# A change to a kernel

A Trainium2 kernel in raw Bass. Each change is traced through the code before it is run; then its result is given, and at the end why.

## The inputs

From the reference program:

~~~python
kernel_name = 'mk_gnn_resnorm_d1_gnn_r32_bd027d'
_drawn_inputs = setup_inputs
def setup_inputs(seed: int=0):
    np.random.seed(seed)
    _w = jnp.asarray
    def _rec_inputs():
        import jax
        import jax.numpy as jnp
        _gk = jax.random.key(seed)
        x = -0.000202 + 1 * jax.random.normal(jax.random.fold_in(_gk, 1), (50000, 128), jnp.float32)
        _s = jax.random.randint(jax.random.fold_in(_gk, 2), (12500,), 0, 50000, jnp.int32)
        _d = jax.random.randint(jax.random.fold_in(_gk, 3), (12500,), 0, 50000, jnp.int32)
        _loop = jnp.arange(50000, dtype=jnp.int32)
        src = jnp.concatenate([_s, _d, _loop])
        dst = jnp.concatenate([_d, _s, _loop])
        _o = jnp.argsort(dst, stable=True)
        src = src[_o]
        dst = dst[_o]
        return (x, src, dst)
    x, src, dst = _rec_inputs()
    def _L0_gnn_setup():
        import jax, jax.numpy as jnp
        import numpy as np
        NUM_LAYERS = 4
        HIDDEN = 128
        N_NODES = 50000
        N_EDGES = 25000
        def _gru_cell(inp, h, w_ih, w_hh, b_ih, b_hh):
            gi = inp @ w_ih.T + b_ih
            gh = h @ w_hh.T + b_hh
            i_r, i_z, i_n = jnp.split(gi, 3, axis=-1)
            h_r, h_z, h_n = jnp.split(gh, 3, axis=-1)
            r = jax.nn.sigmoid(i_r + h_r)
            z = jax.nn.sigmoid(i_z + h_z)
            n = jnp.tanh(i_n + r * h_n)
            return (1.0 - z) * n + z * h
        key = jax.random.key(seed)
        ks = jax.random.split(key, 8)
        s = 1.0 / np.sqrt(HIDDEN)
        node_embed = jax.random.normal(ks[0], (N_NODES, HIDDEN), dtype=jnp.float32)
        edge_index = jax.random.randint(ks[1], (2, N_EDGES), 0, N_NODES, dtype=jnp.int64)
        weight = jax.random.normal(ks[2], (NUM_LAYERS, HIDDEN, HIDDEN), dtype=jnp.float32) * s
        w_ih = jax.random.normal(ks[3], (3 * HIDDEN, HIDDEN), dtype=jnp.float32) * s
        w_hh = jax.random.normal(ks[4], (3 * HIDDEN, HIDDEN), dtype=jnp.float32) * s
        b_ih = jax.random.normal(ks[5], (3 * HIDDEN,), dtype=jnp.float32) * s
        b_hh = jax.random.normal(ks[6], (3 * HIDDEN,), dtype=jnp.float32) * s
        return {'node_embed': node_embed, 'edge_index': edge_index, 'weight': weight, 'w_ih': w_ih, 'w_hh': w_hh, 'b_ih': b_ih, 'b_hh': b_hh}
    _L0_gnn_all = _L0_gnn_setup()
    _L0_gnn_in = {k: v for k, v in _L0_gnn_all.items() if k in ('weight', 'w_ih', 'w_hh', 'b_ih', 'b_hh')}
    del _L0_gnn_all
    return {'x': x, 'src': src, 'dst': dst, 'L0_gnn_weight': _L0_gnn_in['weight'], 'L0_gnn_w_ih': _L0_gnn_in['w_ih'], 'L0_gnn_w_hh': _L0_gnn_in['w_hh'], 'L0_gnn_b_ih': _L0_gnn_in['b_ih'], 'L0_gnn_b_hh': _L0_gnn_in['b_hh']}
def setup_inputs(seed=0):
    import zlib
    import numpy as np
    out = dict(_drawn_inputs(seed))
    spreads = {}
    factors = {}
    for name, (base, spread) in spreads.items():
        noise = np.random.default_rng([zlib.crc32(name.encode()), seed]).standard_normal(out[name].shape)
        drawn = base * np.exp(spread * noise) if base else spread * noise
        out[name] = jnp.asarray(drawn.astype(out[name].dtype))
    for name, factor in factors.items():
        out[name] = (out[name] * factor).astype(out[name].dtype)
    return out
~~~

## The kernel

This version passes the check below. Parts that the changes do not touch are left out, as marked.

~~~python
from contextlib import ExitStack
import concourse.bass as bass
from concourse import mybir
F32 = mybir.dt.float32
F32R = mybir.dt.float32r
I32 = mybir.dt.int32
U8 = mybir.dt.uint8
ALU = mybir.AluOpType
ACT = mybir.ActivationFunctionType
P = 128
BANK = 512
D = 128
ROWS = 125
SIXTEENTHS = 112
RPP = 4
BLK = ROWS * RPP
CP = ROWS + 1
COLS = RPP * CP
# ... lines 19 to 25 left out
HALF = COLS // 2
RING = 5
UNROLL = 10
# ... lines 29 to 38 left out
ROWLAG = 2
OUTLAG = 9
PRE = 3
# ... lines 42 to 51 left out
def build(nc, x, src, dst, weight, w_ih, w_hh, b_ih, b_hh, out):
    N = x.shape[0]
    E = src.shape[0]
    L = weight.shape[0]
    NB = N // BLK
    GROUPS = NB // UNROLL
    TURNS = NB // RING
# ... lines 59 to 72 left out
    with ctx:
# ... lines 74 to 77 left out
        def sem(name):
            return ctx.enter_context(nc.semaphore(name))
        ident = sb("ident", [P, P])
# ... lines 81 to 90 left out
        bih = sb("bih", [P, 3])
        bhh = sb("bhh", [P, 3])
        bsum = sb("bsum", [P, 3])
# ... lines 94 to 130 left out
        before = sb("before", [CHUNK, CHUNK])
# ... lines 132 to 147 left out
        hT = sb("hT", [P, RING, COLS])
# ... lines 149 to 153 left out
        rg = sb("rg", [P, COLS])
        zg = sb("zg", [P, COLS])
        narg = sb("narg", [P, COLS])
        diff = sb("diff", [P, COLS])
        newT = sb("newT", [P, RING, COLS])
        o_rows = sb("o_rows", [ROWS, RING, RPP * D])
        x_rows = sb("x_rows", [ROWS, RING, RPP * D])
        y_rows = sb("y_rows", [ROWS, UNROLL, RPP * D])
        new_flat = newT[:, :, :].rearrange("p r n -> p (r n)")
# ... lines 163 to 168 left out
        bn = sb("bn", [ROWS, UNROLL, RPP, 6])
        mv = sb("mv", [ROWS, UNROLL, RPP, 4])
        veps = sb("veps", [ROWS, UNROLL, RPP])
        rstd = sb("rstd", [ROWS, UNROLL, RPP])
        nmr = sb("nmr", [ROWS, UNROLL, RPP])
        mhalf = sb("mhalf", [ROWS, RING, RPP])
        pH = ps("pH", BANK)
        pA = ps("pA", 2 * BANK)
        pR = ps("pR", BANK)
        pZ = ps("pZ", BANK)
        pHN = ps("pHN", BANK)
        pIN = ps("pIN", BANK)
        pO = ps("pO", BANK)
        sums_of = pA[:, 0:COLS]
        sel_at = [RPP * sum(hi - lo for lo, hi in SPANS[:j]) for j in range(TILES + 1)]
        def bank_of_rows(l, u):
            return (pO, pH)[u % 2 if l == L - 1 else 0]
        def n_bank(u):
            return (pIN[:, 0:COLS], pA[:, BANK:BANK + COLS])[u % 2]
        def of_rows(cols, j):
            return cols.rearrange("p (k r) -> p k r", k=RPP)[:, :, SPANS[j][0]:SPANS[j][1]]
        def first_sums(j):
            return of_rows((sums_of, n_bank(1), n_bank(0))[j], j)
        def selection(u, j):
            return sel[:, u % 2, sel_at[j]:sel_at[j + 1]].rearrange("p (k r) -> p k r", k=RPP)
# ... lines 194 to 211 left out
        s_store = [sem(f"rows_stored_{u}") for u in range(RING)]
        s_cstore = [sem(f"columns_stored_{u}") for u in range(RING)]
# ... lines 214 to 218 left out
        s_ghi = sem("gathered_high_parts")
        s_glo = sem("gathered_low_parts")
        s_ahi = sem("agg_high_parts")
        s_alo = sem("agg_low_parts")
        s_ghi0 = sem("first_block_gathered_high_parts")
        s_glo0 = sem("first_block_gathered_low_parts")
        s_pA0 = sem("first_block_edges_summed")
# ... lines 226 to 231 stand in the diff
        s_agg = sem("agg_made")
        s_R = sem("r_product")
        s_Z = sem("z_product")
        s_HN = sem("hn_product")
        s_IN = sem("in_product")
        s_r = sem("r_gate")
        s_z = sem("z_gate")
        s_n = sem("n_gate")
        s_t1 = sem("r_times_hn")
        s_t2 = sem("n_argument")
        s_d = sem("h_minus_n")
        s_e = sem("z_times_difference")
        s_new = sem("new_state")
        s_pO = sem("state_transposed_back")
        s_o = sem("rows_ready")
# ... lines 247 to 267 left out
        def blocks(eng, step):
            for u in range(UNROLL):
                step(0, u, u == 0, False)
            with eng.Fori(1, GROUPS - 1) as i:
                for u in range(UNROLL):
                    step(i, u, False, False)
            for u in range(UNROLL):
                step(GROUPS - 1, u, False, u == UNROLL - 1)
        def after(i, u, k=1):
            i, u = i + (u + k) // UNROLL, (u + k) % UNROLL
            return UNROLL * i + u, u, i
        def on_from(l, i, u, k):
            if exists(i, u, k):
                b, v, j = after(i, u, k)
                return l, b, v, j
            if l < L - 1:
                return l + 1, (u + k) % UNROLL, (u + k) % UNROLL, 0
            return None
        def ends(tile):
# ... lines 287 to 292 stand in the diff
            if u % RING != at % RING:
                return None
            first = u - at
            hi, hu = i + first // UNROLL, first % UNROLL
            if isinstance(hi, int) and hi < 0:
                return None
            return slice(hu, hu + RING), turn(hi, hu)
        def exists(i, u, k):
            return not isinstance(i, int) or UNROLL * i + u + k < NB
        def exists_before(i, u, k):
            return not isinstance(i, int) or UNROLL * i + u >= k
# ... lines 304 to 308 left out
        def _(sp):
# ... lines 310 to 317 left out
            sp.dma_start(bih[:, :], b_ih.rearrange("(c o) -> o c", c=3), allow_slow_non_contiguous=True).then_inc(s_w, 16)
            sp.dma_start(bhh[:, :], b_hh.rearrange("(c o) -> o c", c=3), allow_slow_non_contiguous=True).then_inc(s_w, 16)
# ... lines 320 to 327 left out
            def load_columns(l, b, u):
                sp.dma_start(hT[:, u % RING, :], columns_of(columns[l], b)).then_inc(s_load[u % RING], 16)
            def store_columns(l, b, u):
                sp.wait_ge(s_new, l * NB + b + 1)
                sp.nop(nofuse=True)
                sp.dma_start(columns_of(columns[l + 1], b), newT[:, u % RING, :]).then_inc(s_cstore[u % RING], 16)
            def store(l, b, u, in_place=False):
                sp.wait_ge(s_o, l * NB + b + 1)
                sp.nop(nofuse=True)
                to = out if l == L - 1 else states[l + 1]
                for part in PARTS:
                    rows = y_rows[part, u, :] if in_place else o_rows[part, u % RING, :]
                    sp.dma_start(rows_of(to, b)[part, :], rows).then_inc(s_store[u % RING], 16)
            def fast_path():
                for l in range(L):
# ... lines 343 to 350 left out
                    def step(i, u, first, last):
                        b = UNROLL * i + u
# ... lines 353 to 369 left out
                        if l and exists(i, u, RING):
                            sp.wait_ge(s_d, l * NB + b + 1)
# ... lines 372 to 375 left out
                        if l < L - 1 and not exists(i, u, RING):
                            sp.wait_ge(s_d, l * NB + b + 1)
                            sp.wait_ge(s_cstore[u % RING], 16 * (TURNS * l + 1))
# ... lines 379 to 389 left out
                for u in range(RING):
                    sp.wait_ge(s_store[u], 32 * TURNS * L)
                    sp.wait_ge(s_cstore[u], 16 * TURNS * (L - 1))
            def general_path():
                sp.wait_ge(s_pH, PRE)
                for u in range(RING):
                    sp.wait_ge(s_xld[u], 32)
                for l in range(L):
                    if l:
                        sp.wait_ge(s_store[0], 32 * NB * l)
# ... lines 400 to 413 left out
                    def one(b, first):
                        if not (first and l == 0):
                            sp.wait_ge(s_store[0], 32 * (l * NB + b))
# ... lines 417 to 424 left out
                sp.wait_ge(s_store[0], 32 * NB * L)
# ... lines 426 to 432 left out
        def _(pool):
            nc.gpsimd.memset(dst_i[:, EC:EC + 1], N).then_inc(s_const, 1)
            nc.gpsimd.memset(ones[:, :], 1.0).then_inc(s_const, 1)
            nc.gpsimd.memset(ident[:, :], 0.0).then_inc(s_zero, 1)
# ... lines 437 to 463 left out
            def split_h(l, b, u, behind=None, whole=False, ready=1):
                cols = slice(0, COLS if whole or l == L - 1 else HALF)
                pool.wait_ge(s_hhi, l * NB + b + ready)
                if behind is not None:
                    pool.wait_ge(s_e, behind)
                nc.gpsimd.tensor_tensor(h_lo[:, u % RING, cols], hT[:, u % RING, cols], h_hi[:, u % RING, cols].bitcast(F32),
                                        ALU.subtract).then_inc(s_hlo, 1)
# ... lines 471 to 474 left out
            def gather(l, b, u, t, used):
# ... lines 476 to 480 left out
                else:
                    pool.wait_ge(s_idx[u % RING], 16 * (TURNS * l + t))
# ... lines 483 to 493 left out
            def fast_path():
                for l in range(L):
                    def step(i, u, first, last):
                        b = UNROLL * i + u
                        if first and l:
                            for v in range(RING):
                                pool.wait_ge(s_store[v], 32 * TURNS * l)
# ... lines 501 to 505 left out
                        half = half_done(i, u, RING + ROWLAG + 1) if l == L - 1 else None
# ... lines 507 to 544 left out
        def _(pe):
# ... lines 546 to 560 left out
            for l, bank in enumerate((pZ, pHN, pIN, pH)):
# ... lines 562 to 565 left out
            def turn_h(g, u, loaded, loads, start):
                pe.wait_ge(loaded, 16 * loads)
                at_least(s_hhi, g, start)
                for k in range(RPP):
                    last = nc.tensor.transpose(pH[:, k * CP:k * CP + ROWS], x_rows[:, u % RING, k * D:(k + 1) * D],
                                               ident[0:ROWS, 0:ROWS])
                last.then_inc(s_pH, 1)
            pe.wait_ge(s_v, V_WEIGHTS)
            for c in range(PRE):
                turn_h(c, c, s_xld[c % RING], 2, c == 0)
            pe.wait_ge(s_v, V_SLOTS)
            for j in range(TILES):
                nc.tensor.transpose(pA[:, j * NB:(j + 1) * NB], slot_dl[0:NB, j * P:(j + 1) * P], ident[0:NB, 0:NB])
            for j in range(TILES):
                last = nc.tensor.transpose(pA[:, BANK + j * NB:BANK + (j + 1) * NB],
                                           slot_src[0:NB, j * P:(j + 1) * P], ident[0:NB, 0:NB])
# ... lines 582 to 584 left out
            nc.tensor.matmul(pR[0:1, 0:1], checks[0:EP, :], ones[0:EP, 0:1], start=True, stop=True).then_inc(s_flag, 1)
# ... lines 586 to 612 left out
            def products_on_state(l, b, u, start, halves, ready=1):
                g = l * NB + b
                pe.wait_ge(s_hlo, g + ready)
                if halves:
                    pe.wait_ge(s_hlov, g + 1 - PRE)
                at_least(s_r, g, start)
                product(l, u, pR[:, 0:COLS], 0, ("state",), True, False)
                at_least(s_t1, g, start)
                product(l, u, pHN[:, 0:COLS], 2, ("state",)).then_inc(s_HN, 1)
            def sum_first(l, start):
                at_least(s_alo if l == L - 1 else s_agg, l * NB, start)
                if l == L - 1:
                    pe.wait_ge(s_hlo, l * NB + 1)
                    for j in range(TILES):
                        nc.tensor.matmul(first_sums(j), ident_r[:, :], of_rows(h_hi[:, 0, :], j), start=True, stop=False)
                        nc.tensor.matmul(first_sums(j), ident_r[:, :], of_rows(h_lo[:, 0, :], j), start=False, stop=False)
                pe.wait_ge(s_sel, l * NB + 1)
                for j in range(TILES):
                    pe.wait_ge(*of_first(j, s_ghi0, s_ghi, l))
                    nc.tensor.matmul(first_sums(j), g_hi[:, 0, j, :], selection(0, j), start=l < L - 1, stop=False)
                    pe.wait_ge(*of_first(j, s_glo0, s_glo, l))
                    nc.tensor.matmul(first_sums(j), g_lo[:, 0, j, :], selection(0, j), start=False,
                                     stop=True).then_inc(s_pA if ends(j) else s_pA0, 1)
            def r_on_sums(l, b, u):
                pe.wait_ge(s_alo, l * NB + b + 1)
                product(l, u, pR[:, 0:COLS], 0, ("in",), False, True).then_inc(s_R, 1)
            def n_on_sums(l, b, u, reused):
                if reused is not None:
                    pe.wait_ge(s_new, reused)
                product(l, u, n_bank(u), 2, ("in",)).then_inc(s_IN, 1)
            def z_product(l, b, u, start):
                at_least(s_z, l * NB + b, start)
                product(l, u, pZ[:, 0:COLS], 1, ("in", "state")).then_inc(s_Z, 1)
            def z_on_state(l, b, u, start):
                at_least(s_z, l * NB + b, start)
                product(l, u, pZ[:, 0:COLS], 1, ("state",), True, False)
            def z_on_sums(l, u):
                product(l, u, pZ[:, 0:COLS], 1, ("in",), False, True).then_inc(s_Z, 1)
            def turn_back(l, b, u, start, added=None):
                g = l * NB + b
                pe.wait_ge(s_new, g + 1)
                if l == L - 1:
                    if start:
                        pe.wait_ge(s_o, l * NB)
                    elif added is not None:
                        pe.wait_ge(s_y, added)
                else:
                    at_least(s_o, g, start and l == 0)
                bank = bank_of_rows(l, u)
                for k in range(RPP):
                    last = nc.tensor.transpose(bank[0:ROWS, k * D:(k + 1) * D], newT[:, u % RING, k * CP:k * CP + ROWS],
                                               ident[:, :])
                last.then_inc(s_pO, 1)
            def fast_path():
                for l in range(L):
                    def step(i, u, first, last):
                        b = UNROLL * i + u
                        start = first and l == 0
                        if first:
                            if l == 0:
                                turn_h(PRE, PRE, s_xld[PRE % RING], 2, False)
                        ramp = isinstance(i, int) and i == 0 and u < RAMP
                        products_on_state(l, b, u, start, l < L - 1 and (l > 0 or exists_before(i, u, PRE)))
                        if first:
# ... lines 677 to 684 left out
                        elif not ramp and exists(i, u, 2):
                            sum_edges(l, *after(i, u, 2)[:2], False)
                        if first:
# ... lines 688 to 690 left out
                        if ramp and u != 2:
                            nu = 5 if u == 3 else u + 1
                            sum_edges(l, nu, nu, False)
                        if not first:
                            pb, pu, _ = after(i, u, -1)
                            turn_back(l, pb, pu, isinstance(i, int) and pb == 0,
                                      pb - 1 if exists_before(i, u, 3) else None)
# ... lines 698 to 704 stand in the diff
                for l in range(L):
                    def edge_row(r, first):
                        k = l * NCH + r
                        pe.wait_ge(s_ediag, k + 1)
                        nc.tensor.matmul(pZ[0:CHUNK, 0:CHUNK], ones[0:CHUNK, 0:CHUNK], e_diag[:, :],
                                         start=True, stop=True).then_inc(s_ebc, 1)
                        pe.wait_ge(s_ev, 5 * k + 2)
                        pe.wait_ge(s_ego[l], 2 * 16 * (r + 1))
                        nc.tensor.matmul(pHN[0:CHUNK, 0:D], e_same[:, :], e_rows[:, :],
# ... lines 714 to 717 left out
                    def one(b, first):
                        start = first and l == 0
                        turn_h(PRE + l * NB + b, 0, s_load[0], l * NB + b + 1, False)
# ... lines 721 to 723 left out
                        for k in range(RPP):
                            last = nc.tensor.transpose(pA[:, k * CP:k * CP + ROWS], y_rows[:, 1, k * D:(k + 1) * D],
                                                       ident[0:ROWS, 0:ROWS])
                        last.then_inc(s_pA, 1)
                        products_on_state(l, b, 0, start, False, PRE + 1)
# ... lines 729 to 731 left out
                        turn_back(l, b, 0, first, b)
# ... lines 733 to 740 left out
        def _(act):
            act.wait_ge(s_const, 7)
            nc.scalar.copy(ident_r[:, :], ident[:, :]).then_inc(s_identr, 1)
            act.wait_ge(s_wt, 1)
            nc.scalar.copy(wT[:, :, :].rearrange("p l d -> p (l d)"), pH[:, 0:L * D]).then_inc(s_wtc, 1)
            nc.scalar.copy(wihT[:, :], pO[:, 0:3 * D]).then_inc(s_wtc, 1)
            nc.scalar.copy(whh_hi[:, :], pR[:, 0:3 * D]).then_inc(s_wtc, 1)
            for l, bank in enumerate((pZ, pHN, pIN, pH)):
                act.wait_ge(s_wf, l + 1)
                nc.scalar.copy(wf_hi[:, l, :], bank[:, 0:3 * D]).then_inc(s_wfc, 1)
            def copy_turned(g, u):
                act.wait_ge(s_pH, g + 1)
                nc.scalar.copy(hT[:, u % RING, :], pH[:, 0:COLS]).then_inc(s_hT, 1)
                nc.scalar.copy(h_hi[:, u % RING, :], pH[:, 0:COLS]).then_inc(s_hhi, 1)
            for c in range(PRE):
                copy_turned(c, c)
            def high_h(l, b, u, loads):
                if l == 0:
                    copy_turned(b, u)
                else:
                    act.wait_ge(s_load[u % RING], 16 * loads)
                    nc.scalar.copy(h_hi[:, u % RING, :], hT[:, u % RING, :]).then_inc(s_hhi, 1)
            def high_gathered(l, b, u, t):
                act.wait_ge(s_gath[u % RING], 16 * TILES * (TURNS * l + t + 1 if u % RING else (TURNS - 1) * l + t))
                nc.scalar.copy(g_hi[:, u % 2, :, :].rearrange("p j d -> p (j d)"),
                               gath[:, u % RING, :, :].rearrange("p j d -> p (j d)")).then_inc(s_ghi, 1)
            def widen(l, b, u):
# ... lines 768 to 770 left out
                nc.scalar.copy(sel[:, u % 2, :], sel8[:, bass.ds(b, 1), :].rearrange("p o c -> p (o c)")).then_inc(s_sel, 1)
            def high_part(l, b, u, summed=False):
                act.wait_ge(s_pA if summed else s_agg, l * NB + b + 1)
                nc.scalar.copy(a_hi[:, u % RING, :], sums_of if summed else aggT[:, :]).then_inc(s_ahi, 1)
            def first_gathered(l, j):
                act.wait_ge(s_gath0[j], 16 * (l + 1))
                nc.scalar.copy(g_hi[:, 0, j, :], gath[:, 0, j, :]).then_inc(s_ghi if ends(j) else s_ghi0, 1)
            def first_high_part(l, j):
                act.wait_ge(*of_first(j, *((s_pA0, s_pA) if l == L - 1 else (s_agg0, s_agg)), l))
                nc.scalar.copy(of_rows(a_hi[:, 0, :], j),
                               first_sums(j) if l == L - 1 else of_rows(aggT[:, :], j)).then_inc(s_ahi if ends(j) else s_ahi0, 1)
            def r_gate(l, b, u, start):
                g = l * NB + b
                if not start:
                    act.wait_ge(s_t1, g)
                act.wait_ge(s_R, g + 1)
                nc.scalar.activation(rg[:, :], pR[:, 0:COLS], ACT.Sigmoid, bias=bsum[:, 0:1]).then_inc(s_r, 1)
            def n_gate(l, b, u):
                act.wait_ge(s_t2, l * NB + b + 1)
                nc.scalar.activation(n_bank(u), narg[:, :], ACT.Tanh, bias=bih[:, 2:3]).then_inc(s_n, 1)
# ... lines 791 to 796 stand in the diff
                    act.wait_ge(s_store[u % RING], 32 * stored)
                nc.scalar.copy(o_rows[:, u % RING, :], pO[0:ROWS, 0:RPP * D]).then_inc(s_o, 1)
            def normalise(u, stored, shifted, part):
                if part == 0:
                    act.wait_ge(s_store[u % RING], 32 * stored)
                    act.wait_ge(s_nmr, shifted)
                for k in range(part * RPP // 2, (part + 1) * RPP // 2):
                    last = nc.scalar.activation(o_rows[:, u % RING, k * D:(k + 1) * D], y_rows[:, u, k * D:(k + 1) * D],
                                                ACT.Identity, bias=nmr[:, u, k:k + 1], scale=rstd[:, u, k:k + 1])
                if part:
                    last.then_inc(s_o, 1)
            def normalise_in_place(u, shifted, columns):
                act.wait_ge(s_nmr, shifted)
                for k in range(columns):
                    row = y_rows[:, u, k * D:(k + 1) * D]
                    last = nc.scalar.activation(row, row, ACT.Identity, bias=nmr[:, u, k:k + 1], scale=rstd[:, u, k:k + 1])
                last.then_inc(s_o, 1)
            def fast_path():
                for l in range(L):
                    final = l == L - 1
                    lag = OUTLAG if final else 2
                    def earlier(t):
                        return None if l == 0 and isinstance(t, int) and t == 0 else TURNS * l + t
                    def rows(i, u):
                        if not final and exists_before(i, u, lag):
                            pb, pu, pi = after(i, u, -lag)
                            rows_out(l, pb, pu, earlier(turn(pi, pu)))
                    def normal(i, u, part):
                        if final and exists_before(i, u, lag):
                            pb, pu, pi = after(i, u, -lag)
                            normalise(pu, earlier(turn(pi, pu)), turn(pi, pu) + 1, part)
                    def step(i, u, first, last):
                        b = UNROLL * i + u
                        if first:
                            for c in range(2):
                                widen(l, c, c)
                            first_gathered(l, 0)
                            first_gathered(l, 1)
                            first_high_part(l, 0)
                            first_gathered(l, 2)
                            first_high_part(l, 1)
                            first_high_part(l, 2)
# ... lines 839 to 845 stand in the diff
                            rows(i, u)
                            if u == 3:
                                widen(l, 5, 5)
                        coming = on_from(l, i, u, PRE)
                        if coming:
                            nl, nb, nu, ni = coming
                            high_h(nl, nb, nu, TURNS * (nl - 1) + turn(ni, nu) + 1)
                            if nl == l and not ramp:
                                high_gathered(l, nb, nu, turn(ni, nu))
                                if not final:
                                    widen(l, nb, nu)
                        if ramp and u == 0:
                            high_gathered(l, 1, 1, 0)
                        if ramp and u == 1:
                            widen(l, 3, 3)
                        if ramp and u == 2:
                            widen(l, 4, 4)
# ... lines 863 to 876 stand in the diff
                        if ramp and u == 0:
                            high_part(l, 1, 1, final)
                            widen(l, 2, 2)
                        if ramp and u == 1:
                            high_gathered(l, 3, 3, 0)
                        if ramp and u == 3:
                            high_gathered(l, 6, 6, 1)
                            high_part(l, 5, 5, final)
                            widen(l, 6, 6)
                    blocks(act, step)
                    for k in range(lag, 0, -1):
# ... lines 888 to 895 stand in the diff
                    def one(b, first):
                        copy_turned(PRE + l * NB + b, 0)
                        high_part(l, b, 0)
                        r_gate(l, b, 0, first and l == 0)
                        n_gate(l, b, 0)
                        z_gate(l, b, 0)
                        if l < L - 1:
                            rows_out(l, b, 0, None if first and l == 0 else l * NB + b)
# ... lines 904 to 914 left out
        def _(dve):
# ... lines 916 to 921 left out
            n_ = slice(0, NB)
# ... lines 923 to 928 left out
            done(v.scalar_tensor_tensor(onehot[0:EP, :], start_row[0:EP, :], cand[0:EP, 0:1], beyond[0:EP, :],
                                        ALU.is_gt, ALU.subtract))
# ... lines 931 to 933 left out
            for j in range(TILES):
                last = v.tensor_scalar(tmp_c[n_, j, 0:MF], found[:, j, 0:MF], range_start[n_, j:j + 1], None,
                                       ALU.is_lt, ALU.add, accum_out=stat[n_, 4 + j:5 + j])
            done(last)
            done(v.tensor_tensor(stat[n_, 8:8 + TILES], found[:, :, MF], stat[n_, 4:4 + TILES], ALU.add))
            done(v.tensor_scalar(stat[n_, 12:12 + TILES], stat[n_, 8:8 + TILES], -1.0, 0.0, ALU.add, ALU.max))
# ... lines 940 to 942 left out
            done(v.tensor_tensor(wide_a[0:EP, :], dst_i[0:EP, 1:EC + 1], dst_i[0:EP, 0:EC], ALU.subtract))
            done(v.tensor_tensor(wide_b[0:EP, :], src_i[0:EP, :], dst_i[0:EP, 0:EC], ALU.not_equal))
            done(v.scalar_tensor_tensor(wide_c[0:EP, :], wide_a[0:EP, :], 1.0, wide_b[0:EP, :],
                                        ALU.is_equal, ALU.mult, accum_out=sums[0:EP, 0:1]))
            done(v.tensor_scalar(wide_c[0:EP, :], wide_a[0:EP, :], 0.0, None, ALU.is_equal, ALU.add,
                                 accum_out=sums[0:EP, 1:2]))
            done(v.tensor_scalar(wide_c[0:EP, :], wide_a[0:EP, :], 1.0, None, ALU.is_equal, ALU.add,
# ... lines 950 to 952 left out
            for j in range(TILES):
                last = v.tensor_scalar(tmp_a[n_, j, :], win_dst[n_, j, 0:WIN], range_start[n_, j:j + 1], None, ALU.subtract)
            done(last)
            done(v.scalar_tensor_tensor(tmp_c[n_, :, :], tmp_a[n_, :, :], 0.0, tmp_b[n_, :, :], ALU.is_ge, ALU.mult))
            for j in range(TILES):
                last = v.scalar_tensor_tensor(tmp_b[n_, j, :], tmp_a[n_, j, :], float(WIDTHS[j]), tmp_c[n_, j, :],
                                              ALU.is_lt, ALU.mult, accum_out=sums[n_, 4 + j:5 + j])
# ... lines 960 to 1023 left out
            done(v.tensor_copy(flag_i[0:1, 0:1], pR[0:1, 0:1]))
            assert steps[0] == V_FLAG
            def low_gathered(l, b, u):
                dve.wait_ge(s_ghi, l * NB + b + 1)
                v.tensor_tensor(g_lo[:, u % 2, :, :], gath[:, u % RING, :, :], g_hi[:, u % 2, :, :].bitcast(F32),
                                ALU.subtract).then_inc(s_glo, 1)
            def low_h(l, b, u):
                dve.wait_ge(s_hhi, l * NB + b + 1)
                v.tensor_tensor(h_lo[:, u % RING, HALF:COLS], hT[:, u % RING, HALF:COLS],
                                h_hi[:, u % RING, HALF:COLS].bitcast(F32), ALU.subtract).then_inc(s_hlov, 1)
            def low_part(l, b, u, summed=False):
# ... lines 1035 to 1037 left out
                v.tensor_tensor(a_lo[:, u % RING, :], sums_of if summed else aggT[:, :], a_hi[:, u % RING, :].bitcast(F32),
                                ALU.subtract).then_inc(s_alo, 1)
            def aggregate(l, b, u, start=False):
# ... lines 1041 to 1045 left out
                v.tensor_tensor(aggT[:, :], sums_of, hT[:, u % RING, :], ALU.add).then_inc(s_agg, 1)
            def first_low_gathered(l, j):
                dve.wait_ge(*of_first(j, s_ghi0, s_ghi, l))
                v.tensor_tensor(g_lo[:, 0, j, :], gath[:, 0, j, :], g_hi[:, 0, j, :].bitcast(F32),
                                ALU.subtract).then_inc(s_glo if ends(j) else s_glo0, 1)
            def first_aggregate(l, j, start):
# ... lines 1052 to 1055 left out
                v.tensor_tensor(of_rows(aggT[:, :], j), first_sums(j), of_rows(hT[:, 0, :], j),
                                ALU.add).then_inc(s_agg if ends(j) else s_agg0, 1)
            def first_low_part(l, j):
# ... lines 1059 to 1061 left out
                v.tensor_tensor(of_rows(a_lo[:, 0, :], j), first_sums(j) if l == L - 1 else of_rows(aggT[:, :], j),
                                of_rows(a_hi[:, 0, :].bitcast(F32), j), ALU.subtract).then_inc(s_alo if ends(j) else s_alo0, 1)
            def r_times_hn(l, b, u):
                g = l * NB + b
                dve.wait_ge(s_HN, g + 1)
                dve.wait_ge(s_r, g + 1)
                v.scalar_tensor_tensor(narg[:, :], pHN[:, 0:COLS], bhh[:, 2:3], rg[:, :],
                                       ALU.add, ALU.mult).then_inc(s_t1, 1)
            def n_argument(l, b, u):
                g = l * NB + b
                dve.wait_ge(s_IN, g + 1)
                dve.wait_ge(s_t1, g + 1)
                v.tensor_tensor(narg[:, :], n_bank(u), narg[:, :], ALU.add).then_inc(s_t2, 1)
            def difference(l, b, u):
                dve.wait_ge(s_n, l * NB + b + 1)
                v.tensor_tensor(diff[:, :], hT[:, u % RING, :], n_bank(u), ALU.subtract).then_inc(s_d, 1)
            def product(l, b, u):
                g = l * NB + b
                dve.wait_ge(s_z, g + 1)
                dve.wait_ge(s_d, g + 1)
                v.tensor_tensor(diff[:, :], zg[:, :], diff[:, :], ALU.mult).then_inc(s_e, 1)
            def new_state(l, b, u, stored=None, turned=None):
                g = l * NB + b
                if stored is not None:
                    dve.wait_ge(s_cstore[u % RING], 16 * stored)
                if turned is not None:
# ... lines 1088 to 1093 stand in the diff
                if written is not None:
                    dve.wait_ge(s_o, written)
                v.scalar_tensor_tensor(y_rows[:, u, :], x_rows[:, xu, :], 2.0,
                                       bank_of_rows(L - 1, u)[0:ROWS, 0:RPP * D], ALU.mult, ALU.add).then_inc(s_y, 1)
            def row_stats(b, u):
                dve.wait_ge(s_y, b + 1)
                for k in range(RPP):
                    last = v.bn_stats(bn[:, u, k, :], y_rows[:, u, k * D:(k + 1) * D])
                last.then_inc(s_bn, 1)
            def moments(s, k, blocks_done):
                dve.wait_ge(s_bn, blocks_done)
                v.tensor_tensor(mv[:, s, :, 0], bn[:, s, :, 1], bn[:, s, :, 4], ALU.add)
                v.scalar_tensor_tensor(mv[:, s, :, 1], bn[:, s, :, 2], D * EPS, bn[:, s, :, 5], ALU.add, ALU.add)
                v.tensor_tensor(mv[:, s, :, 2], bn[:, s, :, 1], bn[:, s, :, 4], ALU.subtract).then_inc(s_mv, 1)
            def squared_difference(s, k):
                dve.wait_ge(s_mv, 2 * k + 1)
                v.scalar_tensor_tensor(mv[:, s, :, 3], mv[:, s, :, 2], 0.25, mv[:, s, :, 2],
                                       ALU.mult, ALU.mult).then_inc(s_mv, 1)
            def variance(s, k):
                dve.wait_ge(s_mv, 2 * k + 2)
                v.scalar_tensor_tensor(veps[:, s, :], mv[:, s, :, 1], 1.0 / D, mv[:, s, :, 3],
                                       ALU.mult, ALU.add).then_inc(s_eps, 1)
            def shift(s, k):
                dve.wait_ge(s_rstd, k + 1)
                v.scalar_tensor_tensor(nmr[:, s, :], mv[:, s, :, 0], -0.5, rstd[:, s, :],
                                       ALU.mult, ALU.mult).then_inc(s_nmr, 1)
            def fast_path():
                for l in range(L):
                    final = l == L - 1
                    def renew(b, u, i):
                        g = l * NB + b
                        t = turn(i, u)
                        again = not (isinstance(t, int) and t == 0 and l == 0)
                        new_state(l, b, u, (TURNS * l + t if not final else TURNS * l) if again else None,
                                  g - RING + 1 if again else None)
                    def remainder(b, u, i):
                        later = not (isinstance(i, int) and i == 0)
                        residual(b, u, u % RING, TURNS + turn(i, u) + 1, l * NB + b - UNROLL + 1 if later else None)
                    def step(i, u, first, last):
                        b = UNROLL * i + u
                        if first:
# ... lines 1135 to 1139 left out
                            if not final:
# ... lines 1141 to 1143 left out
                            if not final:
                                first_aggregate(l, 1, l == 0)
                            first_low_gathered(l, 2)
                            first_low_part(l, 1)
                            if not final:
                                first_aggregate(l, 2, l == 0)
                            first_low_part(l, 2)
                        added = final and exists_before(i, u, ROWLAG)
                        half = half_done(i, u, RING + ROWLAG) if final else None
                        shifted = half_done(i, u, OUTLAG) if final else None
# ... lines 1154 to 1159 stand in the diff
                        if shifted:
                            shift(*shifted)
                        if not first and not last:
                            renew(*after(i, u, -1))
                        n_argument(l, b, u)
                        if ramp and u == 0:
                            low_gathered(l, 1, 1)
# ... lines 1167 to 1174 left out
                        if not final and summed:
                            aggregate(l, *summed)
                        if half:
                            moments(*half, RING * (half[1] + 1))
# ... lines 1179 to 1183 left out
                        if half:
                            squared_difference(*half)
                        if not ramp and exists(i, u, 3):
                            low_gathered(l, *after(i, u, 3)[:2])
                        coming = on_from(l, i, u, PRE)
                        coming = coming if coming and coming[0] < L - 1 else None
                        if coming and not ramp and not last:
                            low_h(*coming[:3])
                        if summed:
                            low_part(l, *summed, final)
                        if ramp and u == 3 and not final:
# ... lines 1195 to 1198 left out
                        if coming and ramp:
                            low_h(*coming[:3])
                        if half:
                            variance(*half)
                        if ramp and u == 1:
                            low_gathered(l, 3, 3)
                        if ramp and u == 3:
                            low_part(l, 5, 5, final)
# ... lines 1207 to 1210 left out
                        if last:
                            renew(b, u, i)
                            if coming:
                                low_h(*coming[:3])
                    blocks(dve, step)
                    if final:
                        def last_rows(k):
                            u = UNROLL - k
                            dve.wait_ge(s_nmr, turn(GROUPS - 1, u) + (1 if k > LATE else 2))
                            for c in range(RPP // 2, RPP):
                                row = y_rows[:, u, c * D:(c + 1) * D]
                                last = v.tensor_scalar(row, row, rstd[:, u, c:c + 1], nmr[:, u, c:c + 1], ALU.mult, ALU.add)
# ... lines 1223 to 1240 left out
            def general_path():
                dve.wait_ge(s_zero, 7)
                v.memset(pA[:, 0:COLS], 0.0).then_inc(s_clear, 1)
                for l in range(L):
                    def edge_row(r, first):
# ... lines 1246 to 1249 left out
                        v.tensor_scalar(e_diag[:, :], ident[0:CHUNK, 0:CHUNK], e_dstf[:, :], None,
                                        ALU.mult).then_inc(s_ediag, 1)
# ... lines 1252 to 1258 left out
                        v.scalar_tensor_tensor(e_at[:, :], e_dup[:, :], 65536.0, e_dstf[:, :],
                                               ALU.mult, ALU.add).then_inc(s_ev, 1)
                        dve.wait_ge(s_esum, k + 1)
                        v.tensor_tensor(e_new[:, :], pHN[0:CHUNK, 0:D], e_old[:, :], ALU.add).then_inc(s_ev, 1)
# ... lines 1263 to 1306 left out
~~~

## The check

Each version is built for the chip and then run in the instruction-level simulator with its race detector on. The run must end, and the outputs must be finite and agree with the reference within bounds. A version can fail by a data race, a semaphore race, a deadlock, NaN or inf, wrong values, a read of memory that it has not written, or a refusal by the build. The simulator fills memory that was never written with NaN and refuses most reads of bytes that still belong to an earlier tile.

## Change 1, to the kernel above

~~~diff
--- before.py
+++ after.py
@@ -226,6 +226,15 @@
         s_agg0 = sem("first_block_agg_made")
         s_ahi0 = sem("first_block_agg_high_parts")
         s_alo0 = sem("first_block_agg_low_parts")
+        s_r_half = sem("last_block_r_first_half")
+        s_t1_half = sem("last_block_r_times_hn_first_half")
+        s_t2_half = sem("last_block_n_argument_first_half")
+        s_n_half = sem("last_block_n_first_half")
+        s_z_half = sem("last_block_z_first_half")
+        s_d_half = sem("last_block_difference_first_half")
+        s_e_half = sem("last_block_product_first_half")
+        s_new_half = sem("last_block_state_first_half")
+        s_pO_half = sem("last_block_turned_back_first_half")
         s_sel8 = sem("selection_bytes_built")
         s_sel = sem("selection_widened")
         s_pA = sem("edges_summed")
@@ -287,6 +296,14 @@
             return tile == TILES - 1
         def of_first(tile, parts, whole, l):
             return (whole, l * NB + 1) if ends(tile) else (parts, (TILES - 1) * l + tile + 1)
+        def of_half(p, half, whole, l):
+            return (whole, (l + 1) * NB) if p else (half, l + 1)
+        def half_cols(p):
+            return slice(p * HALF, (p + 1) * HALF)
+        def last_n_bank(p):
+            return (pHN, pR)[p][:, half_cols(p)]
+        def last_rows_bank(p):
+            return (pH, pIN)[p][0:ROWS, 0:RPP // 2 * D]
         def turn(i, u):
             return UNROLL // RING * i + u // RING
         def half_done(i, u, at):
@@ -698,7 +715,15 @@
                         if l == 0 and exists(i, u, 4):
                             nb, nu, ni = after(i, u, 4)
                             turn_h(nb, nu, s_xld[nu % RING], 2 * (turn(ni, nu) + 1), False)
-                        if last:
+                        if last and l < L - 1:
+                            for p in range(2):
+                                pe.wait_ge(*of_half(p, s_new_half, s_new, l))
+                                for k in range(RPP // 2):
+                                    c = half_cols(p).start + k * CP
+                                    turned = nc.tensor.transpose(last_rows_bank(p)[:, k * D:(k + 1) * D],
+                                                                 newT[:, u % RING, c:c + ROWS], ident[:, :])
+                                turned.then_inc(s_pO if p else s_pO_half, 1)
+                        elif last:
                             turn_back(l, b, u, False, b - 1)
                     blocks(pe, step)
             def general_path():
@@ -791,6 +816,28 @@
             def z_gate(l, b, u):
                 act.wait_ge(s_Z, l * NB + b + 1)
                 nc.scalar.activation(zg[:, :], pZ[:, 0:COLS], ACT.Sigmoid, bias=bsum[:, 1:2]).then_inc(s_z, 1)
+            def last_r(l, p):
+                if p == 0:
+                    act.wait_ge(s_t1, (l + 1) * NB - 1)
+                    act.wait_ge(s_R, (l + 1) * NB)
+                nc.scalar.activation(rg[:, half_cols(p)], pR[:, half_cols(p)], ACT.Sigmoid,
+                                     bias=bsum[:, 0:1]).then_inc(s_r if p else s_r_half, 1)
+            def last_n(l, p):
+                act.wait_ge(*of_half(p, s_t2_half, s_t2, l))
+                nc.scalar.activation(last_n_bank(p), narg[:, half_cols(p)], ACT.Tanh,
+                                     bias=bih[:, 2:3]).then_inc(s_n if p else s_n_half, 1)
+            def last_z(l, p):
+                if p == 0:
+                    act.wait_ge(s_Z, (l + 1) * NB)
+                nc.scalar.activation(zg[:, half_cols(p)], pZ[:, half_cols(p)], ACT.Sigmoid,
+                                     bias=bsum[:, 1:2]).then_inc(s_z if p else s_z_half, 1)
+            def last_rows_out(l, stored):
+                u = UNROLL - 1
+                act.wait_ge(s_store[u % RING], 32 * stored)
+                for p in range(2):
+                    act.wait_ge(*of_half(p, s_pO_half, s_pO, l))
+                    last = nc.scalar.copy(o_rows[:, u % RING, p * RPP // 2 * D:(p + 1) * RPP // 2 * D], last_rows_bank(p))
+                last.then_inc(s_o, 1)
             def rows_out(l, b, u, stored):
                 act.wait_ge(s_pO, l * NB + b + 1)
                 if stored is not None:
@@ -839,7 +886,12 @@
                         ramp = isinstance(i, int) and i == 0 and u < RAMP
                         if not ramp:
                             rows(i, u)
-                        r_gate(l, b, u, first and l == 0)
+                        halves = last and not final
+                        if halves:
+                            for p in range(2):
+                                last_r(l, p)
+                        else:
+                            r_gate(l, b, u, first and l == 0)
                         if ramp:
                             if u == 1:
                                 high_gathered(l, 2, 2, 0)
@@ -863,14 +915,20 @@
                         if ramp and u == 3:
                             high_gathered(l, 5, 5, 1)
                         normal(i, u, 0)
-                        n_gate(l, b, u)
+                        if halves:
+                            for p in range(2):
+                                last_n(l, p)
+                                last_z(l, p)
+                        else:
+                            n_gate(l, b, u)
                         if ramp and u:
                             high_part(l, *after(i, u, 1)[:2], final)
                         if ramp and u == 2:
                             high_gathered(l, 4, 4, 0)
                         if not ramp and exists(i, u, 2):
                             high_part(l, *after(i, u, 2)[:2], final)
-                        z_gate(l, b, u)
+                        if not halves:
+                            z_gate(l, b, u)
                         if final and not ramp and exists(i, u, 3):
                             widen(l, *after(i, u, 3)[:2])
                         normal(i, u, 1)
@@ -888,8 +946,10 @@
                         pb, pu, pi = after(GROUPS, 0, -k)
                         if final:
                             normalise_in_place(pu, turn(pi, pu) + (1 if k > LATE else 2), RPP if k > RING else RPP // 2)
+                        elif k > 1:
+                            rows_out(l, pb, pu, earlier(turn(pi, pu)))
                         else:
-                            rows_out(l, pb, pu, earlier(turn(pi, pu)))
+                            last_rows_out(l, earlier(turn(pi, pu)))
             def general_path():
                 act.wait_ge(s_hlo, PRE)
                 for l in range(L):
@@ -1088,6 +1148,33 @@
                     dve.wait_ge(s_pO, turned)
                 dve.wait_ge(s_e, g + 1)
                 v.tensor_tensor(newT[:, u % RING, :], diff[:, :], n_bank(u), ALU.add).then_inc(s_new, 1)
+            def last_n_argument(l):
+                dve.wait_ge(s_HN, (l + 1) * NB)
+                for p in range(2):
+                    dve.wait_ge(*of_half(p, s_r_half, s_r, l))
+                    v.scalar_tensor_tensor(narg[:, half_cols(p)], pHN[:, half_cols(p)], bhh[:, 2:3], rg[:, half_cols(p)],
+                                           ALU.add, ALU.mult).then_inc(s_t1 if p else s_t1_half, 1)
+                dve.wait_ge(s_IN, (l + 1) * NB)
+                for p in range(2):
+                    dve.wait_ge(*of_half(p, s_t1_half, s_t1, l))
+                    v.tensor_tensor(narg[:, half_cols(p)], n_bank(UNROLL - 1)[:, half_cols(p)], narg[:, half_cols(p)],
+                                    ALU.add).then_inc(s_t2 if p else s_t2_half, 1)
+            def last_state(l, stored):
+                u = UNROLL - 1
+                for p in range(2):
+                    dve.wait_ge(*of_half(p, s_n_half, s_n, l))
+                    v.tensor_tensor(diff[:, half_cols(p)], hT[:, u % RING, half_cols(p)], last_n_bank(p),
+                                    ALU.subtract).then_inc(s_d if p else s_d_half, 1)
+                    dve.wait_ge(*of_half(p, s_z_half, s_z, l))
+                    dve.wait_ge(*of_half(p, s_d_half, s_d, l))
+                    v.tensor_tensor(diff[:, half_cols(p)], zg[:, half_cols(p)], diff[:, half_cols(p)],
+                                    ALU.mult).then_inc(s_e if p else s_e_half, 1)
+                    if p == 0:
+                        dve.wait_ge(s_cstore[u % RING], 16 * stored)
+                        dve.wait_ge(s_pO, (l + 1) * NB - RING)
+                    dve.wait_ge(*of_half(p, s_e_half, s_e, l))
+                    v.tensor_tensor(newT[:, u % RING, half_cols(p)], diff[:, half_cols(p)], last_n_bank(p),
+                                    ALU.add).then_inc(s_new if p else s_new_half, 1)
             def residual(b, u, xu, loads, written=None):
                 dve.wait_ge(s_pO, (L - 1) * NB + b + 1)
                 dve.wait_ge(s_xld[u % RING], 32 * loads)
@@ -1154,6 +1241,12 @@
                         ramp = isinstance(i, int) and i == 0 and u < RAMP
                         if last:
                             renew(*after(i, u, -1))
+                        if last and not final:
+                            last_n_argument(l)
+                            last_state(l, TURNS * l + turn(i, u))
+                            if l + 1 < L - 1:
+                                low_h(*on_from(l, i, u, PRE)[:3])
+                            return
                         r_times_hn(l, b, u)
                         if ramp and u == 1:
                             low_gathered(l, 2, 2)
~~~

### Trace

1. The hunks in order.
- Semaphores: nine `*_half` semaphores are added.
- Helpers: `of_half`, `half_cols`, `last_n_bank` (pHN columns 0:252, pR columns 252:504) and `last_rows_bank` (pH and pIN, rows 0:125, columns 0:256).
- PE: for l < L-1, the last block's turn-back becomes two halves into pH and pIN, counted by s_pO_half and s_pO.
- ACT: `last_r`, `last_n`, `last_z` and `last_rows_out` are added. The last step of l < L-1 uses them, and the final `rows_out` is replaced by `last_rows_out`.
- DVE: `last_n_argument` and `last_state` are added. The last step runs them, then `low_h` if l+1 < L-1, then returns.

2. Sizes. N = 50000 and BLK = 500 give NB = 100, GROUPS = 10, TURNS = 20. COLS = 504 and HALF = 252 = 2*CP. The last block has u = 9, ring slot 4, and `n_bank(9)` is the second bank of pA. In the transposes c is 0, 126, then 252, 378, and c+125 reaches at most 503. Two 128-column outputs fill 256 of the 512 columns in a bank. `p * RPP // 2 * D` gives 0:256 and 256:512 of o_rows. All shapes agree.

3. Counts. For l = 0 every half semaphore reaches 1, and its whole semaphore reaches 100 on p = 1. `of_half` waits for exactly 1 and 100. For l = 2 it waits for 3 and 300. Each whole semaphore still gets one increment per block. `TURNS * l + turn(9,9)` = 20l+19, and `(l + 1) * NB - RING` equals the old g-RING+1 at g = l*NB+99. No count is off.

4. Can the last step wait in a circle? DVE does `renew` of block 98, t1 halves (s_HN, then s_r_half and s_r), then t2 halves (s_IN). ACT issues both `last_r` halves before any wait on t2, then n0, z0, n1, z1. DVE wants n0, z0, n1, z1 in that order. PE needs only s_new_half and s_new. `last_rows_out` follows `rows_out` of block 98, whose turn-back PE issues earlier in the same step. No cycle appears in the printed lines.

5. Does `last_n(0)` write pHN while DVE still reads it? t1(1) reads pHN[:, 252:504], and t2(0) follows it on DVE. ACT waits for s_t2_half, incremented by t2(0). The Trainium skill's VectorE page says the queue is strict FIFO and that an unheld next operation may start earlier than the drain. t2(0) waits only for t1_half, so the question is whether its completion covers t1(1). `moments` already puts a single increment on the third of three operations, and `variance` reads the second one's output behind it. In-order completion of this FIFO is therefore what the working code rests on. t1(1) also starts a whole 252-column operation earlier. This closes with a small reservation.

6. Other banks in that step. `last_n(1)` writes pR[:, 252:504] after `last_r(1)`, since it waits for s_t2, which DVE raises behind its own wait for s_r, while DVE reads pHN for half 0: different banks. ACT reads pZ in z1 while DVE reads pR for half 1. PE turns half 0 into pH while DVE reads pR, and half 1 into pIN while ACT copies from pH. No two engines are paired on one bank here.

7. Same-engine read after write: t2(p) waits for t1(p), the product for d(p), and the new state for e(p). narg half 0 is overwritten after s_r_half, which ACT issued after `n_gate` of block 98. rg is guarded by `act.wait_ge(s_t1, (l + 1) * NB - 1)`. zg half 0 is written after t2_half, and DVE finished block 98's product earlier. newT slot 4 has its s_cstore and s_pO waits on p = 0. All closed.

8. What did the early return drop? With last, `exists(i,u,2)` and `exists(i,u,3)` are false, so there is no aggregate and no low_gathered. `low_h` for (l+1, block 2) is kept for l+1 < 3, as before. Lines 1167 to 1174 and 1179 to 1183 are left out. The difference and product, for which the new code has its own versions, are not printed elsewhere in the step.

9. Can PE overwrite pR or pHN for the next layer while n is still there? `at_least(s_r, g, start)` alone would allow it: s_r is 100 before `last_n(1)`. But PE's own stream waits for s_new = (l+1)*NB before its half 1 transposes, and the final DVE read of pR is that state. `products_on_state` of the next layer comes after. Closed.

10. pH before its new use: in layer 0 ACT's last `copy_turned` is at step 96, and s_new_half depends on later ACT work. After its use: layers 1 and 2 do not turn into pH until their own last block, far behind `at_least(s_o, ...)`. In layer 3 `turn_back` of block 0 waits `s_o >= 300` before block 1 takes pH. Closed.

11. pIN after its new use. ACT reads it in `last_rows_out` of layer l, and that read is reported by s_o = (l+1)*NB. The next writer of pIN is `sum_first(l+1)`, because `first_sums(2)` is `n_bank(0)` = pIN. For l+1 = 1 and 2 the first write stands behind `pe.wait_ge(s_sel, l * NB + 1)`. ACT increments that in `widen(l, 0, 0)`, issued after `last_rows_out`. Those two layers close.

12. Layer 3 differs. Inside `if l == L - 1`, PE issues `nc.tensor.matmul(first_sums(j), ident_r[:, :], of_rows(h_hi[:, 0, :], j), start=True, stop=False)` for j = 0, 1, 2, before the s_sel wait. The printed waits in front are s_alo at 300, s_hlo at 301, and s_r and s_t1 at 300.
- s_alo 300 is block 99's sum, before its gates.
- s_r 300 and s_t1 300 precede the new n.
- s_hlo 301 needs s_hhi 301, which ACT gives in `high_h` at step 97 of layer 2 (PRE = 3), before `last_rows_out(2)`.
None reports ACT's copy from pIN.

13. Could another chain order it? A gather for layer 3 follows all stores of layer 2 on Pool, so s_ghi0 would cover the copy, but that wait is also after the identity matmuls. Pool's call of `split_h(3, 0)` is in left-out lines. If it stood behind the s_store waits, s_hlo 301 would cover the copy. ACT's three-block lead, and placing these matmuls ahead of selections and gathers, point to an early split. A z product might sit between, and s_z 300 comes before the copy too. PE lines 677 to 684 are left out. Before the change pIN had no ACT reader at this point, so the old code needed no s_o wait there: turn-back used pO, and n in pIN was covered by s_new.

14. The overlap is concrete. ACT reads pIN rows 0:125, columns 0:256. PE writes span 2 in every group of 126 columns, two groups of which lie within 0:252, on all 128 partitions. Both the bytes and the bank coincide. The Trainium skill's PSUM page calls for guarding by bank and quadrant with a semaphore. PE issues the r and hn products first, perhaps a few microseconds, so in time the copy likely finishes first and the values come out right. That is timing and no ordering.

15. Forecast. Counts, shapes, deadlock and the half pipeline hold. The weak place is pIN at the border from layer 2 to layer 3: ACT's copy of the turned second half against PE's first identity matmul, with no printed wait connecting them. A race there is the most likely first failure. The doubt is in the left-out Pool and PE lines.

Verdict before the run: it fails with a data race (chance of passing: 40 in 100).

### Result

The version failed with a data race.

~~~text
PsumBankConflict: PSUM bank conflict (core 0): Activation READ(pIN) and the earlier PE WRITE(pIN) both use PSUM bank 6, partitions 0-31, and nothing orders them: the earlier instruction is PE instruction #8836 and engine Activation is only synchronized with PE instructions through #8824.
Prior Instruction I-8811 :  PE Matmult out=[dt.float32@pIN_set+84:[[512, 128], [126, 4], [1, 42]]] in=[dt.float32r@h_lo_set+84:[[2520, 128], [126, 4], [1, 42]], dt.float32r@ident_r_set:[[128, 128], [1, 128]]] start_tensor_calc=False stop_tensor_calc=False tile_size=(128, 128) tile_position=(0, 0) 
Current Instruction I-12798 : ACT TensorCopy wait:S[state_transposed_back]>=300 out=[dt.float32@o_rows_set+2304:[[2560, 125], [1, 256]]] in=[dt.float32@pIN_set:[[512, 125], [1, 256]]]  update:S[rows_ready]++1
~~~

## Trying a fix

Step 12 found it: the PE write at pIN+84 from h_lo is the low identity matmul of `sum_first(3)`, j = 2; the Activation read, waiting for state_transposed_back>=300, is `last_rows_out(2)`, p = 1. PE must wait for rows_ready (`s_o`) at 300 before first touching pIN.

~~~diff
--- before.py
+++ after.py
@@ -642,4 +642,6 @@
                     pe.wait_ge(s_hlo, l * NB + 1)
                     for j in range(TILES):
+                        if ends(j):
+                            pe.wait_ge(s_o, l * NB)
                         nc.tensor.matmul(first_sums(j), ident_r[:, :], of_rows(h_hi[:, 0, :], j), start=True, stop=False)
                         nc.tensor.matmul(first_sums(j), ident_r[:, :], of_rows(h_lo[:, 0, :], j), start=False, stop=False)
~~~

`s_o` reaches 300 only when ACT's second copy is done, so both identity matmuls into pIN follow it. That copy needs the halves PE turned earlier and an older store, likely nothing from layer 3, so no circle appears. `turn_back` of block 0 already waits for the same count. pH stands behind that wait, and layers 1 and 2 behind `s_sel`. The remaining risk is a later conflict in layer 3 that the stop hid. Chance of passing: 88 in 100.

The patched version passed the check.

The run confirms that a PE wait for `s_o` at 300 ahead of the first `first_sums(2)` matmul cures the fault; the patched version was not run on a chip. The wait holds back the pIN sums and what PE issues after them: the identity matmuls of spans 0 and 1 stay ahead of it, and every part of the change remains. That the copy needs nothing from layer 3 was partly a guess at left-out store lines; the run ended, which bears it out.

## Why change 1 failed

The rule, from the Trainium skill's PSUM page: two engines that use one bank and quadrant need a semaphore between them. Before the change, row turn-back in these layers used pO and ACT's copy read pO, so the identity matmuls needed no such wait. A chip is exposed too: simultaneous access raises `PSUM_COLLISION`, and a matmul that lands first destroys state rows still to be copied (not run).

The trace in hindsight. The forecast was right. Step 12 decided it: it listed the waits before the layer 3 identity matmuls and found that "None reports ACT's copy from pIN". Step 14 found the overlap.

One statement in step 14 goes against the message: "in time the copy likely finishes first and the values come out right". The message names the PE write as the earlier instruction and ACT's read as the current one, so right values cannot be assumed. Step 15's "PE's first identity matmul" holds only as the first into pIN, the fifth of the six, since `first_sums(0)` and `first_sums(1)` lie in pA; the reported one is the sixth, and the added wait stands before both.

Step 13 guessed at Pool's unseen `split_h` call and PE's left-out lines. The failing run settles that doubt: nothing there orders the pair. Step 5 credits the strict FIFO queue to the VectorE page; the PSUM and TensorE pages are the ones that state it. Its argument is otherwise untouched, and the patched version passed with those lines unchanged.

To carry over. When a change gives a PSUM bank a new reader on another engine, find the next writer of that bank across the layer border, special last-layer branches included, and check that a wait ahead of its first write covers the new read's completion.
